# Two-layer graph transformer with linear attention, graph layers and expert routing

A Trainium2 kernel in raw Bass, and a series of changes to it. Each change is traced through the code, then its result is given.

The kernel runs two layers over N nodes in T tiles of 128 rows: linear attention with a graph branch beside it (diffusion in the first layer, graph attention in the second), and a routed expert block in each layer. The sync queue streams weights through the `raw` ring, TensorE makes all products and transposes in eight PSUM banks, ScalarE evacuates banks and evaluates exponentials, VectorE does norms, residuals and gating, and GpSimd prepares constants and `rstd`. SBUF buffers are reused under several names, such as `mixed = v`, `h2 = ek` and `qT = ekT`. Each engine follows its own program, and counted semaphores are all that orders one engine against another; VectorE orders its own dependent steps with `dve_step` through `go` and `settle`. `idle_turns` issues matmuls into a bank whose results are not used.

## The inputs

The reference program's inputs, by name, type and shape:

~~~text
x: float32 [256, 512]
src: int32 [8192]
dst: int32 [8192]
L0_gnn_W: float32 [512, 512]
L0_gnn_b: float32 [512]
L0_gnn_diffusion_weights: float32 [4]
L0_mix_w_qkv: float32 [1536, 512]
L0_mix_w_out: float32 [512, 512]
L0_mix_gamma: float32 [512]
L0_ffn_w_gating: float32 [512, 16]
L0_ffn_w1: float32 [16, 512, 64]
L0_ffn_w2: float32 [16, 64, 512]
L1_gnn_W1: float32 [512, 512]
L1_gnn_a_src1: float32 [8, 64]
L1_gnn_a_dst1: float32 [8, 64]
L1_gnn_b1: float32 [512]
L1_gnn_g1: float32 [512]
L1_gnn_beta1: float32 [512]
L1_gnn_W2: float32 [512, 512]
L1_gnn_a_src2: float32 [1, 512]
L1_gnn_a_dst2: float32 [1, 512]
L1_gnn_b2: float32 [512]
L1_gnn_g2: float32 [512]
L1_gnn_beta2: float32 [512]
L1_mix_W_qkv: float32 [512, 1536]
L1_mix_W_out: float32 [512, 512]
L1_mix_b_out: float32 [512]
L1_ffn_Wr: float32 [512, 8]
L1_ffn_br: float32 [8]
L1_ffn_W1: float32 [8, 512, 64]
L1_ffn_b1: float32 [8, 64]
L1_ffn_W2: float32 [8, 64, 512]
L1_ffn_b2: float32 [8, 512]
~~~

## The kernel

This version passes the check below. Parts that the changes do not touch are left out, as marked.

~~~python
import concourse.bass as bass
from concourse import mybir
from contextlib import ExitStack
def gps_two_layers(nc, A, out):
    f32, bf16, f32r = mybir.dt.float32, mybir.dt.bfloat16, mybir.dt.float32r
    i32, u32 = mybir.dt.int32, mybir.dt.uint32
    ALU, ACT, AX = mybir.AluOpType, mybir.ActivationFunctionType, mybir.AxisListType
    P = 128
    N, D = A["x"].shape
    T = N // P
    C = D // P
    EDGES = A["src"].shape[0]
    ET = EDGES // P
    H, HD = 8, 64
    STEPS = A["diffusion"].shape[0] - 1
    EXPERTS = (16, 8)
    FF = 64
    CAP0 = max(min(N, int(N * 2 * 2.0 / EXPERTS[0])), 4)
    CAP1 = max(1, -int(-1.25 * N * 2 // EXPERTS[1]))
    EPS, GATE_EPS = 1e-5, 1e-9
    SLOPE = 0.2
    BIG = 3.0e38
    FAR = 1.0e30
    FIELD_BITS = 12
    FIELD = float(1 << FIELD_BITS)
    ctx = ExitStack()
    with ctx:
        def sb(name, shape, dt=f32):
            return ctx.enter_context(nc.sbuf_tensor(name, shape, dt))
        def sem(name):
            return ctx.enter_context(nc.semaphore(name))
        UNIT, RAWS = 2 * D, 18
        raw = sb("raw", [P, RAWS, UNIT])
        ORDER = ["k0", "q0", "v0", "gnn0", "out0", "w1t", "w2t", "up0", "down0",
# ... lines 35 to 41 left out
        U = len(units)
        class Weight:
            def __init__(self, name):
                self.first, self.width = unit_of[name], A[name].shape[2]
                self.units = A[name].shape[1] * self.width // UNIT
            def unit(self, c):
                return self.first + c * self.width // UNIT
            def at(self, c, c0=0, c1=None):
                o = c * self.width + c0
                n = (self.width if c1 is None else c1) - c0
                return raw[:, (self.first + o // UNIT) % RAWS, o % UNIT:o % UNIT + n]
        ring = sb("ring", [P, 4 * 1024])
        RING = 20
# ... lines 55 to 80 left out
        radix = sb("radix", [P, ET])
        xa = sb("xa", [P, T, D])
        xb = sb("xb", [P, T, D])
        xn = sb("xn", [P, T, D])
        xT = sb("xT", [P, C, N])
        q = sb("q", [P, T, D])
        v = sb("v", [P, T, D])
        ek = sb("ek", [P, T, D])
        ekT = sb("ekT", [P, C, N])
        qT = ekT
        yT = sb("yT", [P, C, N])
        ctxbd = sb("ctxbd", [P, C, P])
        hr = sb("hr", [P, T, D])
        sums_i = hr[:, 0, :].bitcast(i32).rearrange("p (g n) -> p g n", g=2)
# ... lines 95 to 98 left out
        cur_hi = both_hi[:, :, :].rearrange("p i (t n) -> p i t n", t=T)
        cur_lo = both_lo[:, :, :].rearrange("p i (t n) -> p i t n", t=T)
        diffused = sb("diffused", [P, T, D])
        b_down1 = diffused[0:EXPERTS[1], 0, :]
        mixed = v
        count = sb("count", [P, T, N])
        countT = sb("countT", [P, T, N])
        linked = sb("linked", [P, T, N], f32r)
        far = sb("far", [P, T, N])
        iota_i = far[:, 0, :].bitcast(i32)
        edges_i = far[:, 1, 0:2 * ET].bitcast(i32).rearrange("p (a j) -> p a j", a=2)
        hx = sb("hx", [P, T, H, HD + 1])
        h2 = ek
        g_a = hr
        g_b = diffused
        x1g = xn
        A2 = 2 * H + 2
        wa = sb("wa", [P, C, A2])
        al = sb("al", [P, T, 2 * H])
        rows_hi = sb("rows_hi", [EXPERTS[0], 2, N], f32r)
        rows_lo = sb("rows_lo", [EXPERTS[0], 2, N], f32r)
        alT_hi, alT_lo = rows_hi[:, 1, :], rows_lo[:, 1, :]
        mT_hi, mT_lo = rows_hi[:, 0, :], rows_lo[:, 0, :]
        gateT_hi, gateT_lo = rows_hi[:, 1, :], rows_lo[:, 1, :]
        mx = sb("mx", [P, T, H])
        less = sb("less", [P, T, 2 * H])
        mz = less[:, :, 0:H]
        junk = [g[:, :, :].rearrange("p t (a n) -> p (t a) n", a=2) for g in (g_a, g_b)]
        attblk = sb("attblk", [P, C, 2 * H])
        stats = sb("stats", [P, T, 6])
        mv = sb("mv", [P, T, 2])
        veps = sb("veps", [P, T])
        rstd = sb("rstd", [P, T])
        kmax = sb("kmax", [P, C])
        ksum = sb("ksum", [P, C])
        kinv = sb("kinv", [P, C])
        qmax = sb("qmax", [P, T, H])
        qsum = sb("qsum", [P, T, H])
        degree = sb("degree", [P, T])
        degree_w = sb("degree_w", [P, STEPS, T])
        E0 = EXPERTS[0]
        lg = sb("lg", [P, T, E0])
        al_slope = lg[:, :, 0:H]
# ... lines 142 to 152 left out
        bank = [ctx.enter_context(nc.psum_tensor(f"bank{i}", [P, 512], f32)) for i in range(8)]
        x_in, edges_in, small_in, b_down_in = [sem("x_in0"), sem("x_in1")], sem("edges_in"), sem("small_in"), sem("b_down_in")
        raw_in = [sem(f"raw_in{i}") for i in range(RAWS)]
        b_down_ready = sem("b_down_ready")
        consts, iota_ready, iota_bf_ready = sem("consts"), sem("iota_ready"), sem("iota_bf_ready")
        var_ready, rstd_ready, xn_ready = sem("var_ready"), sem("rstd_ready"), sem("xn_ready")
        xT_full, xT_ready = sem("xT_full"), [sem("xT_ready0"), sem("xT_ready1")]
        k_full, kmax_ready, ekT_ready, ek_full, ek_ready = (sem(n) for n in
            ["k_full", "kmax_ready", "ekT_ready", "ek_full", "ek_ready"])
        q_full, q_shifted, q_exp, q_ready, qT_full, qT_ready = (sem(n) for n in
            ["q_full", "q_shifted", "q_exp", "q_ready", "qT_full", "qT_ready"])
        v_full, v_ready, ctx_full, ctx_ready = (sem(n) for n in
            ["v_full", "v_ready", "ctx_full", "ctx_ready"])
        yT_full, yT_ready, o_full, mix_ready = (sem(n) for n in
            ["yT_full", "yT_ready", "o_full", "mix_ready"])
        onehot_used, turn_ready, steps_ready = sem("onehot_used"), sem("turn_ready"), sem("steps_ready")
        onehot_ready, sums_full, countT_ready, count_full, linked_ready, count_ready = (sem(n) for n in
            ["onehot_ready", "sums_full", "countT_ready", "count_full", "linked_ready", "count_ready"])
        h_full, hr_ready, cur_rounded, cur_ready, step_full, step_read = (sem(n) for n in
            ["h_full", "hr_ready", "cur_rounded", "cur_ready", "step_full", "step_read"])
        logits_full, shift_ready, gexp_ready, masks_ready, pos_full = (sem(n) for n in
            ["logits_full", "shift_ready", "gexp_ready", "masks_ready", "pos_full"])
        gate_ready, gateT_full, gateT_rounded, gateT_ready, spread_full = (sem(n) for n in
            ["gate_ready", "gateT_full", "gateT_rounded", "gateT_ready", "spread_full"])
        up_full, up_ready, gated, down_full = (sem(n) for n in
            ["up_full", "up_ready", "gated", "down_full"])
        wa_full, wa_ready, al_full, al_ready, alT_full, alT_rounded, alT_ready = (sem(n) for n in
            ["wa_full", "wa_ready", "al_full", "al_ready", "alT_full", "alT_rounded", "alT_ready"])
        src_full, max_ready, mT_full, mT_rounded, mT_ready, hx_full, hx_ready = (sem(n) for n in
            ["src_full", "max_ready", "mT_full", "mT_rounded", "mT_ready", "hx_full", "hx_ready"])
        dst_full, z_ready, max_full, shifted, exp_ready, weight_ready = (sem(n) for n in
            ["dst_full", "z_ready", "max_full", "shifted", "exp_ready", "weight_ready"])
        agg_full, y_ready, elu_exp, out_ready, stored = (sem(n) for n in
            ["agg_full", "y_ready", "elu_exp", "out_ready", "stored"])
        degree_ready = sem("degree_ready")
        kinv_ready, sign_loaded = sem("kinv_ready"), sem("sign_loaded")
        xn_less_one, sum_full = sem("xn_less_one"), sem("sum_full")
        dve_step, pool_step = sem("dve_step"), sem("pool_step")
        xT_read = {1: (h_full, 2), 2: (up_full, 4), 3: (v_full, 4), 4: (hx_full, 4)}
        last_read = {"k0": (k_full, 2), "q0": (q_full, 2), "v0": (v_full, 2), "gnn0": (h_full, 2),
# ... lines 193 to 196 left out
        def arrived(u):
            return raw_in[u % RAWS], 16 * (u // RAWS + 1)
        block = ctx.enter_context(nc.Block())
        def half(b, i, n=N):
            return bank[b][:, i * n:(i + 1) * n]
        @block.sync
        def _(sp):
            for t in range(T):
                sp.dma_start(xa[:, t, :], A["x"][t * P:(t + 1) * P, :]).then_inc(x_in[t], 16)
            def load(u0, u1):
                for u in range(u0, u1):
                    if u >= RAWS:
                        sp.wait_ge(*last_read[units[u - RAWS][0]])
                    sp.dma_start(raw[:, u % RAWS, :], units[u][1]).then_inc(raw_in[u % RAWS], 16)
# ... lines 211 to 214 left out
            for n in row_names:
                sp.dma_start(row[n], A[n].partition_broadcast(P)).then_inc(small_in, 16)
            sp.dma_start(b_router[:, :], A["b_router"].partition_broadcast(P)).then_inc(small_in, 16)
            sp.dma_start(b_up1[:, :], A["b_up1"]).then_inc(small_in, 16)
# ... lines 219 to 225 left out
            for t in range(T):
                sp.wait_ge(out_ready, t + 1)
                sp.dma_start(out[t * P:(t + 1) * P, :], xa[:, t, :]).then_inc(stored, 16)
            sp.wait_ge(stored, 16 * T)
        SMALLS = 16 * (2 + len(row_names) + 7)
        @block.gpsimd
        def _(pool):
            n = [0]
            def then(ins):
                n[0] += 1
                ins.then_inc(pool_step, 1)
                pool.wait_ge(pool_step, n[0])
            def fill(dst, base, pattern, cm):
                then(nc.gpsimd.affine_select(out=dst, in_=dst.bitcast(f32), compare_op=ALU.not_equal, fill=1.0,
                                             base=base, pattern=pattern, channel_multiplier=cm))
# ... lines 241 to 243 left out
            fill(ident[:, :], 0, [[-1, P]], 1)
            nc.gpsimd.memset(ctxbd[:, :, :], 0.0).then_inc(consts, 1)
            def roots(i):
                for t in range(T):
                    pool.wait_ge(var_ready, T * i + t + 1)
                    nc.gpsimd.tensor_tensor(rstd[:, t:t + 1], veps[:, t:t + 1], minus_half[:, t:t + 1], ALU.pow)\
                        .then_inc(rstd_ready, 1)
# ... lines 251 to 262 left out
            for a in range(2):
                then(nc.gpsimd.tensor_tensor(attblk[:, :, a * H:(a + 1) * H], headmask[:, :, :],
                                             att1[:, a, :].unsqueeze(2).broadcast_to([P, C, H]), ALU.mult))
            nc.gpsimd.memset(hx[:, :, :, HD:HD + 1], 1.0).then_inc(consts, 1)
            roots(1)
            roots(2)
            roots(3)
            pool.wait_ge(xT_full, 6)
            nc.gpsimd.tensor_scalar(xn[:, :, :], xn[:, :, :], -1.0, None, ALU.add).then_inc(xn_less_one, 1)
            roots(4)
            roots(5)
            roots(6)
        @block.scalar
        def _(act):
            def copy(dst, src):
                return nc.scalar.activation(dst, src, ACT.Copy)
            def xT_part(i, b):
                act.wait_ge(xT_full, T * i + 1)
                if i:
                    act.wait_ge(*xT_read[i])
                copy(xT[:, :, 0:P], bank[b][:, :].rearrange("p (c n) -> p c n", c=C)).then_inc(xT_ready[0], 1)
            def mix_exps(L):
                for m in range(C):
# ... lines 286 to 290 left out
            def mix_q(L):
                for t in range(T):
                    act.wait_ge(q_shifted, 2 * L + t + 1)
                    nc.scalar.activation(q[:, t, :], q[:, t, :], ACT.Exp).then_inc(q_exp, 1)
            def mix_v(L, banks, tiles=range(T)):
                for t in tiles:
                    act.wait_ge(v_full, 2 * L + t + 1)
                    if L:
                        act.wait_ge(ctx_full, 1)
                    copy(v[:, t, :], bank[banks[t]][:, :]).then_inc(v_ready, 1)
            def yT_part(L, banks, parts=range(2)):
                for j in parts:
                    act.wait_ge(yT_full, 2 * L + j + 1)
                    if L:
                        act.wait_ge(o_full, 2)
                    copy(yT[:, 2 * j:2 * j + 2, :], bank[banks[j]][:, :].rearrange("p (c n) -> p c n", c=2))\
                        .then_inc(yT_ready, 1)
            def gate_exp(L):
                act.wait_ge(shift_ready, L + 1)
                nc.scalar.activation(prob[:, :, 0:EXPERTS[L]], lg[:, :, 0:EXPERTS[L]], ACT.Exp)\
                    .then_inc(gexp_ready, 1)
            def elu(g, tiles=range(T)):
                for t in tiles:
                    act.wait_ge(y_ready, T * g + t + 1)
                    nc.scalar.activation(g_b[:, t, :], g_a[:, t, :], ACT.Exp).then_inc(elu_exp, 1)
            def diffuse(i, banks):
                for t in range(T):
                    act.wait_ge(step_full, T * i + t + 1)
                    nc.scalar.activation(cur_hi[:, (i + 1) % 2, t, :], bank[banks[t]][:, :], ACT.Copy,
                                         scale=degree[:, t:t + 1]).then_inc(cur_rounded, 1)
            def gateT_part(L, b):
                act.wait_ge(gateT_full, L + 1)
                copy(gateT_hi[0:EXPERTS[L], :], bank[b][0:EXPERTS[L], 0:N]).then_inc(gateT_rounded, 1)
            def steps_part(j0, j1):
                for j in range(j0 + 1, j1, 2):
# ... lines 326 to 342 left out
            for t in range(T):
                act.wait_ge(ek_full, t + 1)
                copy(ek[:, t, :], bank[4 + t][:, :]).then_inc(ek_ready, 1)
            for j in range(2):
                act.wait_ge(qT_full, j + 1)
                copy(qT[:, 2 * j:2 * j + 2, :], bank[4 + j][:, :].rearrange("p (c n) -> p c n", c=2))\
                    .then_inc(qT_ready, 1)
            for t in range(T):
                act.wait_ge(hr_ready, t + 1)
                copy(cur_hi[:, 0, t, :], hr[:, t, :]).then_inc(cur_rounded, 1)
            yT_part(0, (4, 5))
            act.wait_ge(linked_ready, 2)
            copy(count[:, :, :], bank[3][:, :].rearrange("p (c n) -> p c n", c=T)).then_inc(count_ready, 1)
            act.wait_ge(degree_ready, 1)
            diffuse(0, (2, 7))
# ... lines 358 to 369 left out
            def hx_part(t):
                act.wait_ge(hx_full, t + 1)
                copy(hx[:, t, :, 0:HD], bank[2 + t][:, :].rearrange("p (h n) -> p h n", h=H)).then_inc(hx_ready, 1)
            def alT_part(g, b):
                k = (2 * H, 2)[g]
                act.wait_ge(alT_full, g + 1)
                copy(alT_hi[0:k, :], bank[b][0:k, 0:N]).then_inc(alT_rounded, 1)
            def exp_weights(j):
                for s in range(T):
                    act.wait_ge(shifted, 2 * j + s + 1)
                    nc.scalar.activation(logit[:, s, 2 * j:2 * j + 2, :], logit[:, s, 2 * j:2 * j + 2, :],
                                         ACT.Exp).then_inc(exp_ready, 1)
# ... lines 382 to 388 left out
            act.wait_ge(wa_full, 2)
            copy(wa[:, 3, 2 * H:A2], bank[7][:, 3 * A2 + 2 * H:4 * A2]).then_inc(wa_ready, 1)
            xT_part(2, 4)
            alT_part(0, 6)
            hx_part(0)
            act.wait_ge(al_full, 1)
            copy(al[:, :, :], bank[4][:, N:N + T * 2 * H].rearrange("p (t n) -> p t n", t=T)).then_inc(al_ready, 1)
            hx_part(1)
            act.wait_ge(mT_full, 1)
            copy(mT_hi[:, :], bank[2][0:2 * H, 0:N]).then_inc(mT_rounded, 1)
            act.wait_ge(al_ready, 1)
            act.wait_ge(down_full, 2)
# ... lines 401 to 409 left out
            mix_q(1)
            mix_v(1, (5, 4), (0,))
            mix_v(1, (5, 4), (1,))
            for t in range(T):
                act.wait_ge(ek_full, 2 + t + 1)
                copy(ek[:, t, :], bank[2 + t][:, :]).then_inc(ek_ready, 1)
            act.wait_ge(kinv_ready, 1)
            for m in range(C):
                act.wait_ge(qT_full, 2 + m // 2 + 1)
                nc.scalar.activation(qT[:, m, :], half(4 + m // 2, m % 2), ACT.Copy,
                                     scale=kinv[:, m:m + 1]).then_inc(qT_ready, 1)
            elu(0, (0,))
            act.wait_ge(ctx_full, 2)
            for r in range(2):
                p0, p1 = r * HD, (r + 1) * HD
                copy(ctxbd[p0:p1, :, p0:p1], bank[3][p0:p1, :].rearrange("p (m n) -> p m n", m=C)[:, :, p0:p1])\
                    .then_inc(ctx_ready, 1)
            elu(0, (1,))
            xT_part(3, 4)
            alT_part(1, 7)
            act.wait_ge(al_full, 2)
            copy(al[:, :, 0:2], bank[7][:, N:N + T * 2].rearrange("p (t a) -> p t a", t=T))\
                .then_inc(al_ready, 1)
            act.wait_ge(al_ready, 2)
            act.wait_ge(src_full, 5)
            for s in range(T):
                nc.scalar.activation(logit[:, s, 0, :], half(3, 0), ACT.Identity,
                                     bias=al[:, s, 0:1]).then_inc(z_ready, 1)
            act.wait_ge(mT_full, 2)
            copy(mT_hi[0:1, :], bank[6][0:1, 0:N]).then_inc(mT_rounded, 1)
            for s in range(T):
                act.wait_ge(shifted, 8 + s + 1)
                nc.scalar.activation(logit[:, s, 0, :], logit[:, s, 0, :], ACT.Exp).then_inc(exp_ready, 1)
            for t in range(T):
                act.wait_ge(hx_full, 2 + t + 1)
                copy(h2[:, t, :], bank[5 - t][:, :]).then_inc(hx_ready, 1)
            yT_part(1, (5, 4))
            elu(1)
            xT_part(4, 3)
            gate_exp(1)
            act.wait_ge(gexp_ready, 2)
            for m in range(C):
                if m == 2:
                    gateT_part(1, 7)
                act.wait_ge(up_full, 4 + m // 2 + 1)
                nc.scalar.activation(hid[:, m, :], half(m // 2, m % 2), ACT.Gelu, bias=b_up1[:, m:m + 1])\
                    .then_inc(up_ready, 1)
        @block.vector
        def _(dve):
            n = [0]
            V = nc.vector
            def go(ins):
                n[0] += 1
                ins.then_inc(dve_step, 1)
                return ins
            def settle(but=0):
                dve.wait_ge(dve_step, n[0] - but)
            def variance(i, t, src):
                go(V.bn_stats(stats[:, t, :], src))
                settle()
                go(V.bn_aggr(mv[:, t, :], stats[:, t, :]))
                settle()
                if i:
                    dve.wait_ge(rstd_ready, T * (i - 1) + t + 1)
                V.tensor_scalar(veps[:, t:t + 1], mv[:, t, 1:2], EPS, None, ALU.add).then_inc(var_ready, 1)
# ... lines 475 to 487 left out
            def norm_rows(i, dst, src, t):
                dve.wait_ge(rstd_ready, T * i + t + 1)
                V.tensor_scalar(dst, src, mv[:, t, 0:1], rstd[:, t:t + 1], ALU.subtract, ALU.mult)\
                    .then_inc(xn_ready, 1)
            def xT_part(i, b):
                dve.wait_ge(xT_full, T * i + 2)
                if i:
                    dve.wait_ge(*xT_read[i])
                V.tensor_copy(xT[:, :, P:2 * P], bank[b][:, :].rearrange("p (c n) -> p c n", c=C))\
                    .then_inc(xT_ready[1], 1)
            def k_max(L, parts=range(2)):
                for j in parts:
                    dve.wait_ge(k_full, 2 * L + j + 1)
                    V.tensor_reduce(kmax[:, 2 * j:2 * j + 2], bank[4 + j][:, :].rearrange("p (c n) -> p c n", c=2),
                                    AX.X, ALU.max, negate=True).then_inc(kmax_ready, 1)
            def bc(a, shape):
                return a.unsqueeze(len(a.shape)).broadcast_to(shape)
            def q_shift(L, banks):
                def src(t):
                    return bank[banks[t]][:, :].rearrange("p (h n) -> p h n", h=H)
# ... lines 508 to 510 left out
                for t in range(T):
                    settle(T - 1 - t)
                    V.tensor_tensor(q[:, t, :].rearrange("p (h n) -> p h n", h=H), src(t),
                                    bc(qmax[:, t, :], [P, H, HD]), ALU.subtract).then_inc(q_shifted, 1)
            def q_norm(L):
                qh = q[:, :, :].rearrange("p t (h n) -> p t h n", h=H)
# ... lines 517 to 525 left out
                for t in range(T):
                    V.tensor_tensor(qh[:, t], qh[:, t], bc(qsum[:, t, :], [P, H, HD]), ALU.mult).then_inc(q_ready, 1)
            def context(b):
                dve.wait_ge(ekT_ready, 4)
                go(V.reciprocal(kinv[:, :], ksum[:, :]))
                settle()
                dve.wait_ge(ctx_full, 1)
                dve.wait_ge(consts, 1)
                for r in range(2):
                    p0, p1 = r * HD, (r + 1) * HD
                    src = bank[b][p0:p1, :].rearrange("p (m n) -> p m n", m=C)[:, :, p0:p1]
                    V.tensor_tensor(ctxbd[p0:p1, :, p0:p1], src, bc(kinv[p0:p1, :], [HD, C, HD]), ALU.mult)\
                        .then_inc(ctx_ready, 1)
            def gates(L, b, pb):
                E = EXPERTS[L]
# ... lines 541 to 543 left out
                def pairs(a):
                    return a[:, :, 0:2 * E].rearrange("p t (a e) -> p t a e", a=2)
# ... lines 546 to 622 left out
            def gateT_part(L, b):
                E = EXPERTS[L]
                dve.wait_ge(gateT_rounded, L + 1)
                V.tensor_tensor(gateT_lo[0:E, :], bank[b][0:E, 0:N], gateT_hi[0:E, :].bitcast(f32), ALU.subtract)\
                    .then_inc(gateT_ready, 1)
            def gate_hidden(L, banks):
                pairs = 4 if L == 0 else 2
                def scaled(j):
                    dve.wait_ge(up_ready, 8 * L + 2 * j + 2)
                    dve.wait_ge(spread_full, 4 * L + j + 1)
                    two = slice(2 * j, 2 * j + 2)
                    V.tensor_tensor(hid[:, two, :], hid[:, two, :],
                                    bank[banks[j]][:, :].rearrange("p (c n) -> p c n", c=2), ALU.mult)\
                        .then_inc(gated, 1)
# ... lines 637 to 703 left out
            def hidden_rows(t):
                dve.wait_ge(h_full, t + 1)
                V.tensor_tensor(hr[:, t, :], bank[t][:, :], row["b_gnn0"], ALU.add).then_inc(hr_ready, 1)
            hidden_rows(0)
            context(6)
# ... lines 709 to 735 left out
            STEPB = ((2, 7), (3, 4), (2, 7))
# ... lines 737 to 747 left out
            def add_step(i, t):
                dve.wait_ge(step_full, T * i + t + 1)
                V.scalar_tensor_tensor(diffused[:, t, :], bank[STEPB[i][t]][:, :], degree_w[:, i, t:t + 1],
                                       diffused[:, t, :], ALU.mult, ALU.add).then_inc(step_read, 1)
# ... lines 752 to 767 left out
            def residual(t):
                dve.wait_ge(step_read, 4 + t + 1)
                go(V.scalar_tensor_tensor(xb[:, t, :], diffused[:, t, :], 0.0, mixed[:, t, :], ALU.max, ALU.add))
                settle()
                variance(2, t, xb[:, t, :])
# ... lines 773 to 798 left out
            def alT_part(g, b):
                k = (2 * H, 2)[g]
                dve.wait_ge(alT_rounded, g + 1)
                V.tensor_tensor(alT_lo[0:k, :], bank[b][0:k, 0:N], alT_hi[0:k, :].bitcast(f32), ALU.subtract)\
                    .then_inc(alT_ready, 1)
            alT_part(0, 6)
            PAIR = (0, 1, 6, 7)
# ... lines 806 to 872 left out
            def elu(g, dst, base, work, then):
                for t in range(T):
                    dve.wait_ge(y_ready, T * g + t + 1)
                    go(V.scalar_tensor_tensor(work[:, t, :], g_a[:, t, :], 0.0, base(t), ALU.max, ALU.add))
                for t in range(T):
                    settle()
                    dve.wait_ge(elu_exp, T * g + t + 1)
                    then(V.scalar_tensor_tensor(dst[:, t, :], g_b[:, t, :], 1.0, work[:, t, :], ALU.min, ALU.add))
            AGG = ((0, 6), (1, 7))
            def divided(u):
                def src(t):
                    return bank[AGG[t][u]][:, 0:4 * (HD + 1)].rearrange("p (h n) -> p h n", h=4)
# ... lines 885 to 899 left out
            dve.wait_ge(xn_less_one, 1)
            elu(0, x1g, lambda t: xn[:, t, :], xn, lambda ins: ins.then_inc(xn_ready, 1))
            xT_part(3, 3)
            alT_part(1, 7)
            dve.wait_ge(src_full, 5)
            for t in range(T):
                go(V.tensor_tensor_reduce(out=junk[0][:, t, :], in0=half(2, 0), in1=far[:, t, :],
                                          scale=1.0, scalar=-BIG, op0=ALU.add, op1=ALU.max, accum_out=mx[:, t, 0:1]))
            dve.wait_ge(al_ready, 2)
            settle()
            go(V.tensor_tensor(mx[:, :, 0:1], mx[:, :, 0:1], al[:, :, 1:2], ALU.add))
            settle()
            V.scalar_tensor_tensor(mz[:, :, 0:1], mx[:, :, 0:1], SLOPE, mx[:, :, 0:1], ALU.mult, ALU.max)\
                .then_inc(max_ready, 1)
            dve.wait_ge(z_ready, 18)
            z = logit[:, :, 0, :]
            go(V.scalar_tensor_tensor(z, z, SLOPE, z, ALU.mult, ALU.max))
            settle()
            dve.wait_ge(mT_rounded, 2)
            V.tensor_tensor(mT_lo[0:1, :], bank[6][0:1, 0:N], mT_hi[0:1, :].bitcast(f32), ALU.subtract)\
                .then_inc(mT_ready, 1)
            dve.wait_ge(max_full, 5)
            for s in range(T):
                V.tensor_tensor(logit[:, s, 0, :], logit[:, s, 0, :], half(7, 0), ALU.subtract).then_inc(shifted, 1)
            for s in range(T):
                dve.wait_ge(exp_ready, 8 + s + 1)
                V.scalar_tensor_tensor(logit[:, s, 0, :], logit[:, s, 0, :], BIG, countT[:, s, :], ALU.min, ALU.mult)\
                    .then_inc(weight_ready, 1)
            go(V.scalar_tensor_tensor(mixed[:, :, :], x1g[:, :, :], -1.0, xa[:, :, :], ALU.add, ALU.add))
            settle()
            go(V.tensor_tensor(mixed[:, :, :], mixed[:, :, :], row["b_out1"].unsqueeze(1).broadcast_to([P, T, D]),
                               ALU.add))
            dve.wait_ge(sum_full, 1)
            for t in range(T):
                go(V.reciprocal(mx[:, t, 1:2], bank[(2, 6)[t]][:, 0:1]))
            settle()
            def scaled(t):
                dve.wait_ge(agg_full, 4 + t + 1)
                go(V.scalar_tensor_tensor(g_a[:, t, :], bank[(3, 7)[t]][:, :], mx[:, t, 1:2], row["b2"],
                                          ALU.mult, ALU.add))
            def centred(t):
                go(V.scalar_tensor_tensor(g_a[:, t, :], g_a[:, t, :], mv[:, t, 0:1], row["g2"],
                                          ALU.subtract, ALU.mult))
                settle()
            def normal(t):
                dve.wait_ge(rstd_ready, T * 5 + t + 1)
                V.scalar_tensor_tensor(g_a[:, t, :], g_a[:, t, :], rstd[:, t:t + 1], row["beta2"],
                                       ALU.mult, ALU.add).then_inc(y_ready, 1)
            def positive(t):
                dve.wait_ge(y_ready, T + t + 1)
                go(V.scalar_tensor_tensor(mixed[:, t, :], g_a[:, t, :], 0.0, mixed[:, t, :], ALU.max, ALU.add))
            def negative(t):
                settle()
                dve.wait_ge(elu_exp, T + t + 1)
                go(V.scalar_tensor_tensor(mixed[:, t, :], g_b[:, t, :], 1.0, mixed[:, t, :], ALU.min, ALU.add))
            def summed(t):
                settle()
                dve.wait_ge(o_full, 2 + t + 1)
                go(V.tensor_tensor(xb[:, t, :], bank[t][:, :], mixed[:, t, :], ALU.add))
                settle()
                variance(6, t, xb[:, t, :])
            scaled(0)
            settle()
            variance(5, 0, g_a[:, 0, :])
            scaled(1)
            centred(0)
            normal(0)
            variance(5, 1, g_a[:, 1, :])
            centred(1)
            positive(0)
            normal(1)
# ... lines 971 to 973 left out
            negative(1)
            norm_rows(6, xn[:, 0, :], xb[:, 0, :], 0)
            summed(1)
            norm_rows(6, xn[:, 1, :], xb[:, 1, :], 1)
            xT_part(4, 4)
            gates(1, 5, 6)
            gateT_part(1, 7)
            gate_hidden(1, (2, 5))
            for t in range(T):
                dve.wait_ge(down_full, 2 + t + 1)
                V.tensor_tensor(xa[:, t, :], bank[3 + t][:, :], xb[:, t, :], ALU.add).then_inc(out_ready, 1)
        @block.tensor
        def _(pe):
            mm = nc.tensor.matmul
            def product(dst, lhs, rhs, k):
                for c in range(k):
                    ins = mm(dst, lhs(c), rhs(c), start=c == 0, stop=c == k - 1)
                return ins
            def xT_at(c, t=None):
                return xT[:, c, :] if t is None else xT[:, c, t * P:(t + 1) * P]
            def weights_in(w):
                for u in range(w.first, w.first + w.units):
                    pe.wait_ge(*arrived(u))
            def xT_made(i, src, banks, tiles=range(T)):
                for t in tiles:
                    pe.wait_ge(xn_ready, T * i + t + 1)
                    for c in range(C):
                        ins = nc.tensor.transpose(bank[banks[t]][:, c * P:(c + 1) * P], src[:, t, c * P:(c + 1) * P],
                                                  ident[:, :])
                    ins.then_inc(xT_full, 1)
# ... lines 1004 to 1029 left out
            def qT_made(banks):
                for j in range(2):
                    for m in (2 * j, 2 * j + 1):
                        for t in range(T):
                            o = (m % 2) * N + t * P
                            ins = nc.tensor.transpose(bank[banks[j]][:, o:o + P], q[:, t, m * P:(m + 1) * P],
                                                      ident[:, :])
                    ins.then_inc(qT_full, 1)
            def context(b):
                for m in range(C):
                    cols = slice(m * P, (m + 1) * P)
                    ins = product(bank[b][:, cols], lambda t: ek[:, t, cols], lambda t: v[:, t, cols], T)
                ins.then_inc(ctx_full, 1)
            def yT_made(L, banks):
                for m in range(C):
                    ins = mm(half(banks[m // 2], m % 2), ctxbd[:, m, :], qT[:, m, :], start=True, stop=True)
                    if m % 2:
                        ins.then_inc(yT_full, 1)
# ... lines 1048 to 1054 left out
            def selected(dst, selector, rows_hi, rows_lo):
                mm(dst, selector, rows_hi, start=True, stop=False)
                return mm(dst, selector, rows_lo, start=False, stop=True)
            def positions(L, b):
                E2 = 2 * EXPERTS[L]
                E = EXPERTS[L]
# ... lines 1061 to 1067 left out
            def gate_rows(L, b):
                E = EXPERTS[L]
# ... lines 1070 to 1073 left out
            def gate_spread(L, banks):
                E = EXPERTS[L]
# ... lines 1076 to 1090 left out
            def down(name, t, dst, k, L, opened, part=None):
                w = Weight(name)
                cols = slice(t * P, (t + 1) * P)
                for m in part or range(k):
                    if t == 0:
                        pe.wait_ge(gated, 4 * L + m // 2 + 1)
                        pe.wait_ge(*arrived(w.unit(m)))
                    ins = mm(dst, hid[:, m, cols], w.at(m), start=m == 0 and not opened, stop=m == k - 1)
                if m == k - 1:
                    ins.then_inc(down_full, 1)
            def narrow_rows(dst, w, i):
                for t in range(T):
                    pe.wait_ge(xT_ready[t], i + 1)
                return product(dst, w, xT_at, C)
            def logits(b, L, i, tiles=range(T)):
                E = EXPERTS[L]
# ... lines 1107 to 1110 left out
                if t == T - 1:
                    ins.then_inc(logits_full, 1)
            def attention_weights(g, b, kc):
                w = Weight(("w1t", "w2t")[g])
                weights_in(w)
                o = kc * A2 + (2 * H if g else 0)
                return product(bank[b][:, o:o + (2 if g else 2 * H)], lambda m: w.at(m, kc * P, (kc + 1) * P),
                               (lambda m: att2[:, :, m]) if g else (lambda m: attblk[:, m, :]), C)
            def idle_turns(b, count):
                for _ in range(count):
                    mm(half(b, 0), iota_bf[:, 0:P], iota_bf[:, :], start=True, stop=True)
# ... lines 1122 to 1147 left out
            pe.wait_ge(q_ready, 2)
            pe.wait_ge(ek_ready, 2)
            qT_made((4, 5))
            pe.wait_ge(v_ready, 2)
# ... lines 1152 to 1158 left out
            ins.then_inc(count_full, 1)
            pe.wait_ge(ctx_ready, 2)
            pe.wait_ge(qT_ready, 2)
            yT_made(0, (4, 5))
# ... lines 1163 to 1188 left out
            diffuse(2, (2, 7))
            attention_weights(0, 6, 0)
            idle_turns(5, 7)
            attention_weights(0, 6, 1)
            idle_turns(5, 7)
            attention_weights(0, 6, 2)
            idle_turns(5, 3)
            pe.wait_ge(step_read, 4)
            xT_made(1, xn, (4, 5), (0,))
            attention_weights(0, 6, 3).then_inc(wa_full, 1)
            idle_turns(5, 12)
            xT_made(1, xn, (4, 5), (1,))
            pe.wait_ge(mix_ready, 2)
            pe.wait_ge(step_read, 6)
            pe.wait_ge(wa_ready, 1)
            logits(6, 0, 1, (0,))
            idle_turns(2, 5)
            logits(6, 0, 1, (1,))
            up("up0", 0, 4)
            positions(0, 7)
            up("up0", 4, 6)
            gate_rows(0, 6)
            up("up0", 6, 7)
            gate_spread(0, (4, 5, 7, 6))
            up("up0", 7, 8)
            for part in (range(0, 4), range(4, 8)):
                for t in range(T):
                    down("down0", t, bank[t][:, :], 8, 0, False, part)
            idle_turns(5, 6)
            attention_weights(1, 7, 3).then_inc(wa_full, 1)
            idle_turns(5, 6)
            xT_made(2, xn, (4, 5), (0,))
            idle_turns(5, 4)
            xT_made(2, xn, (4, 5), (1,))
            idle_turns(6, 6)
            def node_rows(g, b, i):
                k, o = ((2 * H, 0), (2, 2 * H))[g]
                narrow_rows(bank[b][0:k, 0:N], lambda c: wa[:, c, o:o + k], i).then_inc(alT_full, 1)
            def node_terms(g, b):
                k = (2 * H, 2)[g]
                for t in range(T):
                    dst, cols = bank[b][:, N + t * k:N + (t + 1) * k], slice(t * P, (t + 1) * P)
                    mm(dst, alT_hi[0:k, cols], pick[0:k, 0:k, 0], start=True, stop=False)
                    ins = mm(dst, alT_lo[0:k, cols], pick[0:k, 0:k, 0], start=False, stop=True)
                ins.then_inc(al_full, 1)
# ... lines 1234 to 1238 left out
            PAIR = (0, 1, 6, 7)
            def broadcast(b, row, rows_hi, rows_lo, full):
                for h in range(2):
                    ins = selected(half(b, h), pick[:, row + h, :], rows_hi, rows_lo)
                ins.then_inc(full, 1)
            pe.wait_ge(alT_ready, 1)
# ... lines 1245 to 1260 left out
            def target_rows(j):
                if j >= 2:
                    pe.wait_ge(shifted, 2 * (j - 2) + 2)
                broadcast((0, 6)[j % 2], 2 * j, mT_hi, mT_lo, dst_full)
                broadcast((1, 7)[j % 2], H + 2 * j, mT_hi, mT_lo, max_full)
# ... lines 1266 to 1282 left out
            AGG = ((0, 6), (1, 7))
            def aggregate(u):
                pe.wait_ge(weight_ready, 4 * u + 4)
                pe.wait_ge(shifted, 2 * u + 6)
                for t in range(T):
                    for h in range(4 * u, 4 * u + 4):
                        o = (h % 4) * (HD + 1)
                        ins = product(bank[AGG[t][u]][:, o:o + HD + 1],
                                      lambda s: logit[:, s, h, t * P:(t + 1) * P], lambda s: hx[:, s, h, :], T)
                    ins.then_inc(agg_full, 1)
            aggregate(0)
            aggregate(1)
            rows_of("v1", (5, 4), v_full, 2, (1,))
            pe.wait_ge(q_shifted, 4)
            ek_made(1, (2, 3))
            pe.wait_ge(q_ready, 4)
            pe.wait_ge(v_ready, 4)
            qT_made((4, 5))
            pe.wait_ge(ek_ready, 4)
            context(3)
            pe.wait_ge(qT_ready, 2 + C)
            xT_made(3, x1g, (4, 3), (0,))
            pe.wait_ge(ctx_ready, 4)
            xT_made(3, x1g, (4, 3), (1,))
            node_rows(1, 7, 3)
            gat2 = Weight("gat2")
            weights_in(gat2)
            mm(bank[5][:, :], xT_at(0, 0), gat2.at(0), start=True, stop=False)
            pe.wait_ge(alT_ready, 2)
            for a in range(2):
                ins = selected(half((2, 3)[a], 0), pick[0:2, a, :], alT_hi[0:2, :], alT_lo[0:2, :])
            ins.then_inc(src_full, 1)
            node_terms(1, 7)
            mm(bank[5][:, :], xT_at(1, 0), gat2.at(1), start=False, stop=False)
            pe.wait_ge(max_ready, 6)
            for t in range(T):
# ... lines 1319 to 1323 left out
            pe.wait_ge(mT_ready, 2)
            selected(half(7, 0), pick[0:1, 0, :], mT_hi[0:1, :], mT_lo[0:1, :]).then_inc(max_full, 1)
            rows_of("gat2", (5, 4), hx_full, 3, (1,))
            pe.wait_ge(weight_ready, 10)
            for t in range(T):
                ins = product(bank[(2, 6)[t]][:, 0:1], lambda s: logit[:, s, 0, t * P:(t + 1) * P],
                              lambda s: ones[:, 0:1], T)
            ins.then_inc(sum_full, 1)
            pe.wait_ge(hx_ready, 4)
            for t in range(T):
                product(bank[(3, 7)[t]][:, :], lambda s: logit[:, s, 0, t * P:(t + 1) * P], lambda s: h2[:, s, :], T)\
                    .then_inc(agg_full, 1)
            yT_made(1, (5, 4))
            idle_turns(0, 6)
            pe.wait_ge(yT_ready, 4)
            for t in range(T):
                attn_out("out1", t).then_inc(o_full, 1)
            idle_turns(4, 8)
            xT_made(4, xn, (3, 4), (0,))
            idle_turns(4, 24)
            xT_made(4, xn, (3, 4), (1,))
            idle_turns(6, 5)
            logits(5, 1, 4)
            up("up1", 0, 2)
            up("up1", 2, 3, (0, 1))
# ... lines 1349 to 1351 left out
            up("up1", 3, C, (2, 3))
            idle_turns(2, 12)
            gate_rows(1, 7)
            idle_turns(2, 6)
            gate_spread(1, (2, 5))
            pe.wait_ge(b_down_ready, 1)
            for t in range(T):
                dst = bank[3 + t][:, :]
                cols = slice(t * P, (t + 1) * P)
                g_hi, g_lo = gateT_hi[0:EXPERTS[1], cols], gateT_lo[0:EXPERTS[1], cols]
                mm(dst, g_hi, b_down_hi[:, :], start=True, stop=False)
                mm(dst, g_hi, b_down_lo[:, :], start=False, stop=False)
# ... lines 1364 to 1367 left out
def _chunks(a):
    c = a.shape[0] // 128
    return a.reshape(c, 128, -1).transpose(1, 0, 2)
def kernel(**inputs):
# ... lines 1372 to 1379 left out
    def experts_in(w):
        return _chunks(w.transpose(1, 0, 2).reshape(w.shape[1], -1))
    def experts_out(w):
        return _chunks(w.reshape(-1, w.shape[2]))
    def column(v):
        return v.reshape(-1, 128).T
# ... lines 1386 to 1406 left out
    aps = {k: nc.dram_tensor("in_" + k, v.shape, mybir.dt.from_np(v.dtype), kind="ExternalInput").ap()
           for k, v in arrays.items()}
    out = nc.dram_tensor("out", a["x"].shape, mybir.dt.from_np(a["x"].dtype), kind="ExternalOutput").ap()
# ... lines 1410 to 1413 left out
~~~

## The check

Each version is built for the chip and then run in the instruction-level simulator with its race detector on. The run must end, and the outputs must be finite and agree with the reference within bounds. A version can fail by a data race (a PSUM bank conflict among them), a semaphore race, a deadlock, NaN or inf, wrong values, a read of memory that it has not written, or a refusal by the build. The simulator fills memory that was never written with NaN and refuses most reads of bytes that still belong to an earlier tile.

## Change 1, to the kernel above

~~~diff
--- before.py
+++ after.py
@@ -108,7 +108,7 @@
         iota_i = far[:, 0, :].bitcast(i32)
         edges_i = far[:, 1, 0:2 * ET].bitcast(i32).rearrange("p (a j) -> p a j", a=2)
         hx = sb("hx", [P, T, H, HD + 1])
-        h2 = ek
+        h2 = hx[:, :, :, :].rearrange("p t h n -> p t (h n)")[:, :, 0:D]
         g_a = hr
         g_b = diffused
         x1g = xn
@@ -419,11 +419,6 @@
                 nc.scalar.activation(qT[:, m, :], half(4 + m // 2, m % 2), ACT.Copy,
                                      scale=kinv[:, m:m + 1]).then_inc(qT_ready, 1)
             elu(0, (0,))
-            act.wait_ge(ctx_full, 2)
-            for r in range(2):
-                p0, p1 = r * HD, (r + 1) * HD
-                copy(ctxbd[p0:p1, :, p0:p1], bank[3][p0:p1, :].rearrange("p (m n) -> p m n", m=C)[:, :, p0:p1])\
-                    .then_inc(ctx_ready, 1)
             elu(0, (1,))
             xT_part(3, 4)
             alT_part(1, 7)
@@ -443,6 +438,11 @@
             for t in range(T):
                 act.wait_ge(hx_full, 2 + t + 1)
                 copy(h2[:, t, :], bank[5 - t][:, :]).then_inc(hx_ready, 1)
+            act.wait_ge(ctx_full, 2)
+            for r in range(2):
+                p0, p1 = r * HD, (r + 1) * HD
+                copy(ctxbd[p0:p1, :, p0:p1], bank[4][p0:p1, :].rearrange("p (m n) -> p m n", m=C)[:, :, p0:p1])\
+                    .then_inc(ctx_ready, 1)
             yT_part(1, (5, 4))
             elu(1)
             xT_part(4, 3)
@@ -925,9 +925,9 @@
                 dve.wait_ge(exp_ready, 8 + s + 1)
                 V.scalar_tensor_tensor(logit[:, s, 0, :], logit[:, s, 0, :], BIG, countT[:, s, :], ALU.min, ALU.mult)\
                     .then_inc(weight_ready, 1)
-            go(V.scalar_tensor_tensor(mixed[:, :, :], x1g[:, :, :], -1.0, xa[:, :, :], ALU.add, ALU.add))
-            settle()
-            go(V.tensor_tensor(mixed[:, :, :], mixed[:, :, :], row["b_out1"].unsqueeze(1).broadcast_to([P, T, D]),
+            go(V.scalar_tensor_tensor(q[:, :, :], x1g[:, :, :], -1.0, xa[:, :, :], ALU.add, ALU.add))
+            settle()
+            go(V.tensor_tensor(q[:, :, :], q[:, :, :], row["b_out1"].unsqueeze(1).broadcast_to([P, T, D]),
                                ALU.add))
             dve.wait_ge(sum_full, 1)
             for t in range(T):
@@ -947,15 +947,15 @@
                                        ALU.mult, ALU.add).then_inc(y_ready, 1)
             def positive(t):
                 dve.wait_ge(y_ready, T + t + 1)
-                go(V.scalar_tensor_tensor(mixed[:, t, :], g_a[:, t, :], 0.0, mixed[:, t, :], ALU.max, ALU.add))
+                go(V.scalar_tensor_tensor(q[:, t, :], g_a[:, t, :], 0.0, q[:, t, :], ALU.max, ALU.add))
             def negative(t):
                 settle()
                 dve.wait_ge(elu_exp, T + t + 1)
-                go(V.scalar_tensor_tensor(mixed[:, t, :], g_b[:, t, :], 1.0, mixed[:, t, :], ALU.min, ALU.add))
+                go(V.scalar_tensor_tensor(q[:, t, :], g_b[:, t, :], 1.0, q[:, t, :], ALU.min, ALU.add))
             def summed(t):
                 settle()
                 dve.wait_ge(o_full, 2 + t + 1)
-                go(V.tensor_tensor(xb[:, t, :], bank[t][:, :], mixed[:, t, :], ALU.add))
+                go(V.tensor_tensor(xb[:, t, :], bank[t][:, :], q[:, t, :], ALU.add))
                 settle()
                 variance(6, t, xb[:, t, :])
             scaled(0)
@@ -1298,11 +1298,9 @@
             pe.wait_ge(q_ready, 4)
             pe.wait_ge(v_ready, 4)
             qT_made((4, 5))
-            pe.wait_ge(ek_ready, 4)
-            context(3)
             pe.wait_ge(qT_ready, 2 + C)
             xT_made(3, x1g, (4, 3), (0,))
-            pe.wait_ge(ctx_ready, 4)
+            pe.wait_ge(ek_ready, 4)
             xT_made(3, x1g, (4, 3), (1,))
             node_rows(1, 7, 3)
             gat2 = Weight("gat2")
@@ -1333,6 +1331,9 @@
             for t in range(T):
                 product(bank[(3, 7)[t]][:, :], lambda s: logit[:, s, 0, t * P:(t + 1) * P], lambda s: h2[:, s, :], T)\
                     .then_inc(agg_full, 1)
+            context(4)
+            idle_turns(0, 6)
+            pe.wait_ge(ctx_ready, 4)
             yT_made(1, (5, 4))
             idle_turns(0, 6)
             pe.wait_ge(yT_ready, 4)
~~~

The change moves the second layer's context product after the last aggregation, through bank 4, places h2 in a view of hx, and builds the final residual in q. Two things are to be checked: whether ek and v hold the second layer's keys and values until context(4) has read them, and whether all earlier reads of hx and q have ended before their new contents are written.

ACT fills ek through `copy(ek[:, t, :], bank[2 + t][:, :])` and v through `mix_v`; PE waits for `ek_ready` 4 and `v_ready` 4 ahead of `context(4)`. The later copies into h2 land in hx, in the first 512 of each tile's 8 × 65 = 520 elements, and the residual, `positive` and `negative` write q. Both operands stay intact. Bank 3 is free for the second tile of `xT_made(3, ...)`, since `ek_ready` 4 covers ACT's ek copy out of it. Bank 4 is free too: `hx_ready` 4 covers its h2 copy, and `ctx_ready` 4 covers the ctxbd copies before `yT_made(1, (5, 4))`. ACT waits for `ctx_full` 2 only after those h2 copies, so neither engine blocks the other.

hx was read by `aggregate(0)` and `aggregate(1)`. ACT's h2 copies wait for `hx_full` 3 and 4, raised by the gat2 matmuls, which PE issues afterwards; the Trainium skill's TensorE page has matmuls complete in program order.

q was read by `qT_made((4, 5))`. PE's fifth `src_full` increment follows those transposes, and DVE passes `dve.wait_ge(src_full, 5)` before it first writes the residual into q. Both reuses are ordered.

Verdict: it passes the check.

Result: the version passed the check.

## Change 2, to the kernel above

~~~diff
--- before.py
+++ after.py
@@ -1214,11 +1214,12 @@
             for part in (range(0, 4), range(4, 8)):
                 for t in range(T):
                     down("down0", t, bank[t][:, :], 8, 0, False, part)
-            idle_turns(5, 6)
+            attention_weights(1, 7, 1)
+            idle_turns(5, 5)
+            attention_weights(1, 7, 2)
+            idle_turns(5, 2)
+            xT_made(2, xn, (4, 5), (0,))
             attention_weights(1, 7, 3).then_inc(wa_full, 1)
-            idle_turns(5, 6)
-            xT_made(2, xn, (4, 5), (0,))
-            idle_turns(5, 4)
             xT_made(2, xn, (4, 5), (1,))
             idle_turns(6, 6)
             def node_rows(g, b, i):
@@ -1300,10 +1301,10 @@
             qT_made((4, 5))
             pe.wait_ge(ek_ready, 4)
             context(3)
+            pe.wait_ge(ctx_ready, 4)
             pe.wait_ge(qT_ready, 2 + C)
-            xT_made(3, x1g, (4, 3), (0,))
-            pe.wait_ge(ctx_ready, 4)
-            xT_made(3, x1g, (4, 3), (1,))
+            yT_made(1, (5, 2))
+            xT_made(3, x1g, (4, 3))
             node_rows(1, 7, 3)
             gat2 = Weight("gat2")
             weights_in(gat2)
~~~

The change adds attention_weights calls into bank 7, rearranges the idle turns around them, and adds a yT_made(1, (5, 2)) call ahead of xT_made(3, ...). Two things are to be checked: whether yT_full at 3 and 4 means that banks 5 and 4 hold what yT_part(1, (5, 4)) must copy, and whether bank 7 has no pending reader when the added calls write it.

`yT_made` raises yT_full twice per call: `yT_made(0, (4, 5))` reaches 2, the added call 3 and 4, and the remaining `yT_made(1, (5, 4))` 5 and 6. `yT_part(1, (5, 4))` waits for `2 * L + j + 1`, which is 3 and 4, so the added call satisfies it. By then the gat2 matmuls have overwritten bank 5, and bank 4 was never that call's target: ACT would copy graph rows.

A collision comes before those values count. Ahead of the remaining call PE's last wait is `pe.wait_ge(hx_ready, 4)`, which covers ACT's h2 copies. ACT's next instruction is the yT copy out of bank 5, free to start on the early count, while PE's first matmul writes `half(5, 0)`. Nothing orders that write against the read. The Trainium skill's PSUM page calls two engines on one bank and quadrant at once an error with corrupted reads.

Bank 7's reader after `gate_spread(0, (4, 5, 7, 6))` is `scaled(2)` inside `gate_hidden`, which raises gated to 3; `down` waits for gated up to 4 before the added calls, so that place is clear.

Verdict: it fails with a data race.

Result: the version failed with a data race.

~~~text
PsumBankConflict: PSUM bank conflict (core 0): PE WRITE(bank5) and the earlier Activation READ(bank5) both use PSUM bank 5, partitions 0-31, and nothing orders them: the earlier instruction is Activation instruction #130 and engine PE is only synchronized with Activation instructions through #129. Two engines may not access one 2048-byte PSUM bank within the same 32-partition quadrant at the same time, reads included and whether or not their bytes overlap (here partitions 0-127 on Activation and 0-127 on PE): the bank is one single-ported RAM per partition and the hardware does not arbitrate. On trn2 the NEFF runs to completion and NRT reports TRAINIUM_NC_ERROR_TYPE_PSUM_COLLISION (NRT_EXEC_COMPLETED_WITH_ERR, code 1004), a colliding read can return corrupted data and a colliding Activation or DVE write is mostly dropped; measured for every pairing of a PE write, an Activation read or write and a DVE read or write in one block, clean across quadrants and across banks. Order the two with a semaphore wait, or put them on different banks. (neuron-cc's scheduler fences such pairs, in a pass concourse does not run; Tile serializes the accesses to each PSUM bank.)
[cut]
~~~

## Change 3, on top of change 1

~~~diff
--- before.py
+++ after.py
@@ -108,7 +108,7 @@
         iota_i = far[:, 0, :].bitcast(i32)
         edges_i = far[:, 1, 0:2 * ET].bitcast(i32).rearrange("p (a j) -> p a j", a=2)
         hx = sb("hx", [P, T, H, HD + 1])
-        h2 = hx[:, :, :, :].rearrange("p t h n -> p t (h n)")[:, :, 0:D]
+        h2 = ek
         g_a = hr
         g_b = diffused
         x1g = xn
@@ -947,15 +947,15 @@
                                        ALU.mult, ALU.add).then_inc(y_ready, 1)
             def positive(t):
                 dve.wait_ge(y_ready, T + t + 1)
-                go(V.scalar_tensor_tensor(q[:, t, :], g_a[:, t, :], 0.0, q[:, t, :], ALU.max, ALU.add))
+                go(V.scalar_tensor_tensor(mixed[:, t, :], g_a[:, t, :], 0.0, mixed[:, t, :], ALU.max, ALU.add))
             def negative(t):
                 settle()
                 dve.wait_ge(elu_exp, T + t + 1)
-                go(V.scalar_tensor_tensor(q[:, t, :], g_b[:, t, :], 1.0, q[:, t, :], ALU.min, ALU.add))
+                go(V.scalar_tensor_tensor(mixed[:, t, :], g_b[:, t, :], 1.0, mixed[:, t, :], ALU.min, ALU.add))
             def summed(t):
                 settle()
                 dve.wait_ge(o_full, 2 + t + 1)
-                go(V.tensor_tensor(xb[:, t, :], bank[t][:, :], q[:, t, :], ALU.add))
+                go(V.tensor_tensor(xb[:, t, :], bank[t][:, :], mixed[:, t, :], ALU.add))
                 settle()
                 variance(6, t, xb[:, t, :])
             scaled(0)
~~~

The change makes h2 a name for ek again and has positive, negative and summed work on mixed, while the residual and b_out1 are still summed into q. Two things are to be checked: whether mixed holds that residual sum when positive first reads it, and whether ek holds the second layer's key exponentials when context(4) reads it.

The residual and `row["b_out1"]` are still summed into `q[:, :, :]`, but `positive` reads `mixed[:, t, :]`, and `mixed = v` holds the layer's attention values. The residual never enters the sum. For ek, ACT's `copy(h2[:, t, :], bank[5 - t][:, :])` overwrites the key exponentials before hx_ready reaches 4, and `context(4)` runs after PE's wait for that count. Both places yield wrong numbers, which count only once the run has ended.

A third place breaks during it. PE raises agg_full to 5 and 6 with its two aggregation products and then issues `context(4)`, which reads `v[:, t, cols]`. DVE waits for 5 and 6 in `scaled(0)` and `scaled(1)`. Between there and `positive(0)` it waits only for rstd_ready, which GpSimd raises, and for its own counts; `dve.wait_ge(y_ready, T + t + 1)` asks for 3, which `normal(0)` on DVE supplies.

So DVE knows PE only through the aggregation product just before `context(4)`. `positive(0)` writes `mixed[:, 0, :]`, that is v, while the context matmuls may still be reading it: a write-after-read race.

Verdict: it fails with a data race.

Result: the version failed with a data race.

~~~text
RaceCondition: Single-core race (core 0)
WRITE(v) without proper synchronization with prior op READ(v) which is PE instruction #584, but this WRITE is only synchronized with PE instructions through #583.
Prior Instruction I-2110 :  PE Matmult out=[dt.float32@bank4_set:[[512, 128], [1, 128]]] in=[dt.float32@v_set:[[1024, 128], [1, 128]], dt.float32@ek_set:[[1024, 128], [1, 128]]] start_tensor_calc=True stop_tensor_calc=False tile_size=(128, 128) tile_position=(0, 0) 
[cut]
~~~

## Change 4, on top of change 1

~~~diff
--- before.py
+++ after.py
@@ -951,7 +951,7 @@
             def negative(t):
                 settle()
                 dve.wait_ge(elu_exp, T + t + 1)
-                go(V.scalar_tensor_tensor(q[:, t, :], g_b[:, t, :], 1.0, q[:, t, :], ALU.min, ALU.add))
+                go(V.scalar_tensor_tensor(mixed[:, t, :], g_b[:, t, :], 1.0, mixed[:, t, :], ALU.min, ALU.add))
             def summed(t):
                 settle()
                 dve.wait_ge(o_full, 2 + t + 1)
~~~

The change makes negative read and write mixed, while positive and summed continue to use q. Two things are to be checked: whether q[:, t, :] includes both ELU terms when summed adds it to bank[t], and whether context(4) has finished reading v, the buffer that mixed names, before negative writes it.

q starts as x1g - 1.0 + xa plus `row["b_out1"]`, and `positive(t)` adds max(g_a, 0). The ELU's other term, min(g_b, 1) with g_b the exponential of g_a, is now added by `negative(t)` into `mixed[:, t, :]`, which is v. `summed(t)` then adds `q[:, t, :]` to `bank[t]`. That q contains the -1 and the positive part but lacks min(exp(g_a), 1), an amount above 0 and up to 1 in each element.

The write into v is ordered. `negative(t)` waits for elu_exp at 3 and 4, which ACT's `elu(1)` raises. In ACT's program `act.wait_ge(ctx_full, 2)` stands ahead of `elu(1)`, and that count comes from the last matmul of `context(4)`. The context product has therefore read v before DVE changes it, and no race arises.

For tile 1, `negative(1)` updates mixed and `summed(1)` follows without that term. The short sum becomes `xb[:, 1, :]`, which is normalised and also added into the output, so the values are wrong.

Verdict: it gives wrong values.

Result: the version gave wrong values.

~~~text
output 0 (256, 512): relative error 2.956e-01 (under 2e-2 is asked for); farthest at (137, 303): 3.918121099472046 for 7.725986480712891
~~~
